# A change to a kernel

A Trainium2 kernel in raw Bass for eight cores. Each change is traced through the code before it is run; then its result is given, and at the end why.

## The inputs

From the reference program:

~~~python
kernel_name = 'mk_adaln_d2_jaxref_r8_e6a54d'
~~~

The reference program's inputs, by name, type and shape, before any split over the cores:

~~~text
L0_attn_x: float32 [8, 512, 128]
L0_attn_W_qkv: float32 [128, 384]
L0_attn_b_qkv: float32 [384]
L0_attn_W_out: float32 [128, 128]
L0_attn_b_out: float32 [128]
L0_ffn_gate_w: float32 [8, 128]
L0_ffn_rms_w: float32 [128]
L0_ffn_W1: float32 [8, 352, 128]
L0_ffn_W2: float32 [8, 352, 128]
L0_ffn_W3: float32 [8, 128, 352]
L0_c: float32 [8, 128]
L0_wmod: float32 [128, 768]
L1_attn_Wq: float32 [128, 128]
L1_attn_bq: float32 [128]
L1_attn_Wk: float32 [128, 128]
L1_attn_bk: float32 [128]
L1_attn_Wv: float32 [128, 1024]
L1_attn_bv: float32 [1024]
L1_attn_gamma: float32 [128]
L1_attn_beta: float32 [128]
L1_ffn_w_gate: float32 [352, 128]
L1_ffn_w_up: float32 [352, 128]
L1_ffn_w_down: float32 [128, 352]
L1_c: float32 [8, 128]
L1_wmod: float32 [128, 768]
~~~

## The kernel

This version passes the check below. Parts that the changes do not touch are left out, as marked.

~~~python
import math
from contextlib import ExitStack
import concourse.bass as bass
from concourse import mybir
F32 = mybir.dt.float32
F32R = mybir.dt.float32r
BF16 = mybir.dt.bfloat16
U32 = mybir.dt.uint32
ALU = mybir.AluOpType
ACT = mybir.ActivationFunctionType
AX = mybir.AxisListType
CORES = 8
P = 128
S, D = 512, 128
TB = S // P
E, DE = 8, 352
EH = E // 2
# ... lines 18 to 24 left out
HALVES = (range(0, TB // 2), range(TB // 2, TB))
BANK = 512
S_BANKS, T_BANKS = 3, 2
RING = S_BANKS + T_BANKS
class Attention:
    def __init__(self, name, heads, causal):
        self.name, self.heads, self.causal = name, heads, causal
        self.dk = D // heads
        self.rows = 2 + 3 * self.dk + (2 if causal else 0)
        self.block = 28 if causal else 64
        self.per = 4 if causal else 2
        assert self.rows <= self.block
        self.used = self.per * self.block
# ... lines 38 to 44 stand in the diff
        self.units = [[(0, 0)], [(1, 0)], [(2, 0), (3, 256)]] if causal else [[(k, 0)] for k in range(TB)]
        starts = [sum(self.width(v) for v in range(u)) for u in range(len(self.units))]
        self.starts, self.columns = starts, starts[-1] + self.width(len(self.units) - 1)
        self.place = {k: (u, starts[u] + c) for u, unit in enumerate(self.units) for k, c in unit}
    def keys(self, q):
        return P * (q + 1) if self.causal else S
    def first_query(self, k):
        return P * k if self.causal else 0
# ... lines 53 to 55 left out
    def tasks(self, early, between):
        order, behind, credit = list(early), [], 0.0
        given, cost = 1.2, {"T": 1.0, "PV": 0.5 if self.causal else 0.8, "OT": 1.0}
# ... lines 59 to 65 left out
        last = len(self.score_tiles) - 1
        for s in range(self.tiles):
            for n, tile in enumerate(self.score_tiles):
                order.append(("S", s, *tile))
# ... lines 70 to 81 left out
                        [("M", self.tiles - 1)] + self.merge(behind, self.second(self.tiles - 1)))
    def causal_tail(self, behind):
        s, g, last = self.tiles - 1, self.groups - 1, len(self.units) - 1
        turned = lambda u: [("T", s * self.per + i, u) for i in range(self.per)]
        before = [task for task in behind if task[0] == "T"]
# ... lines 87 to 113 left out
    def blocks(self, *half):
# ... lines 115 to 117 left out
        self.banks, self.count, self.ready, self.read, self.kinds = banks, len(read), ready, read, kinds
# ... lines 119 to 121 left out
class Slot:
    def __init__(self, slots, layer, *task):
        self.slots, self.n = next((s, s.number[layer, task]) for s in slots if task[0] in s.kinds)
        which = self.n % self.slots.count
        self.bank, self.read = self.slots.banks[:, which, :], self.slots.read[which]
    def wait_free(self, pe):
        wait(pe, self.read, self.n // self.slots.count)
    def made(self, instruction):
        instruction.then_inc(self.slots.ready, 1)
    def wait_ready(self, engine):
        engine.wait_ge(self.slots.ready, self.n + 1)
    def wait_read(self, engine):
        engine.wait_ge(self.read, self.n // self.slots.count + 1)
def columns(half):
    return slice(S // 2 * half, S // 2 * (half + 1))
def wait(engine, semaphore, value):
    if value > 0:
        engine.wait_ge(semaphore, value)
def wait_all(engine, waits):
    for semaphore, value in waits:
        engine.wait_ge(semaphore, value)
# ... lines 143 to 152 stand in the diff
    def keep(self, pe, bank, columns):
        pe.wait_ge(self.ready, 1)
        for first in range(0, columns, BANK):
            n = min(BANK, columns - first)
            self.nc.tensor.matmul(bank[:, 0:n], self.zeros[:, 0:P], self.zeros[:, 0:n], start=True, stop=True)
def spread(row, blocks=TB):
    return row.unsqueeze(1).broadcast_to([P, blocks, row.shape[-1]])
def moments(nc, steps, stats, mv, source, blocks):
    for t in blocks:
        last = nc.vector.bn_stats(stats[:, t, :], source(t))
    steps.then(last)
    for t in blocks:
        last = nc.vector.bn_aggr(mv[:, t, :], stats[:, t, :])
    steps.then(last)
def normalize(nc, out, source, mv, rstd, blocks):
    for t in blocks:
        last = nc.vector.tensor_scalar(out[:, t, :], source[:, t, :], mv[:, t, 0:1], rstd[:, t:t + 1],
                                       ALU.subtract, ALU.mult)
    return last
class Rstd:
    def __init__(self, nc, sem, name, power):
        self.nc, self.power = nc, power
        self.var_ready, self.rstd_ready = sem(f"{name}_var_ready"), sem(f"{name}_rstd_ready")
        self.asked = self.given = 0
    def ask(self, variance, eps):
# ... lines 178 to 183 stand in the diff
        self.given += 1
# ... lines 185 to 202 stand in the diff
WHOLES = 2.0 ** 23 + 8.0
class Quantizer:
    STEPS, SIZE = 8, 4
    def __init__(self, nc, sb, done, width):
        self.nc, self.done = nc, done
# ... lines 208 to 211 left out
    def wait_done(self, engine, use):
        engine.wait_ge(self.done, self.STEPS * (use + 1))
    def scalar(self, act, use, width):
        act.wait_ge(self.done, self.STEPS * use + self.SIZE)
        self.nc.scalar.activation(self.size[:, 0:width], self.z[:, 0:width], ACT.Abs, scale=LEAD)\
            .then_inc(self.done, 1)
    def vector(self, dve, use, n, out, x):
        v, width = self.nc.vector, x.shape[-1]
        blocks = width // FP4
        unit, inverse = self.unit[:, 0:blocks], self.inverse[:, 0:blocks]
        z, size = self.z[:, 0:width], self.size[:, 0:width]
        def split(a):
            return a.rearrange("p (n c) -> p n c", c=FP4)
        def each(a):
            return a.unsqueeze(2).broadcast_to([P, blocks, FP4])
        if n == self.SIZE:
            return
        wait(dve, self.done, self.STEPS * use + n)
        if n == 0:
            last = v.tensor_reduce(unit, split(x), AX.X, ALU.max, apply_absolute_value=True)
        if n == 1:
            last = v.tensor_scalar(unit, unit, 1.0 / 12.0, 0.5e-12, ALU.mult, ALU.max)
        if n == 2:
            last = v.reciprocal(inverse, unit)
        if n == 3:
            last = v.scalar_tensor_tensor(split(z), split(x), BELOW, each(inverse), ALU.mult, ALU.mult)
        if n == 5:
            last = v.scalar_tensor_tensor(z, size, WHOLES, z, ALU.max, ALU.add)
        if n == 6:
            last = v.scalar_tensor_tensor(z, size, WHOLES, z, ALU.max, ALU.subtract)
        if n == 7:
            last = v.scalar_tensor_tensor(split(out), split(z), -1.0, each(unit), ALU.mult, ALU.mult)
        last.then_inc(self.done, 1)
class AttentionPhase:
# ... lines 246 to 248 left out
        self.stats = sb(f"{name}_stats", [P, TB, 6])
        self.mv = sb(f"{name}_mv", [P, TB, 2])
        self.rstd = sb(f"{name}_rstd", [P, TB])
# ... lines 252 to 254 left out
        self.sem = {n: sem(f"{name}_{n}") for n in (
            "masked", "keys_ready", "hn_ready", "high_ready", "max_chain", "max_ready", "t_ready", "p_ready",
            "pv_ready", "ot_ready", "rec_ready")}
# ... lines 258 to 264 left out
        banks, last = self.shared["banks"], self.transposed(self.att.heads - self.att.per, 0)
# ... lines 266 to 272 left out
    def tensor(self, pe, kind, *k):
        nc, att, sh, w, sem = self.nc, self.att, self.shared, self.w, self.sem
        ident = sh["ident"]
        qs, hT, pt, pv = sh["qs"], sh["hT"], sh["pt"], sh["pv"]
        dk = att.dk
        if kind in self.KINDS:
# ... lines 279 to 285 left out
            if kind in ("QB", "KB"):
                if kind == "KB" and k[0] == 0:
                    sh["clock"].keep(pe, pv, att.keep["KB"])
                self.slot("HT", *k).wait_read(pe)
                wait_all(pe, w["qk_ready"])
            if kind in ("Q", "K"):
                if k[0] == 0:
                    sh["clock"].keep(pe, pv, att.keep[kind])
                for half in range(len(HALVES)):
                    self.slot(kind + "B", half).wait_read(pe)
# ... lines 296 to 317 left out
                last = nc.tensor.transpose(bank[:, t * P:(t + 1) * P], sh["hn"][:, t, :], ident[:, :])
# ... lines 319 to 335 left out
        if kind == "S":
            s, n, i = k
            self.slot("Q", s).wait_read(pe)
            h = s * att.per + i
            if i == att.per - 1:
                self.slot("K", s).wait_read(pe)
# ... lines 342 to 350 left out
        if kind == "T":
# ... lines 352 to 354 left out
            if h % att.per == 0 and u == 0:
                self.slot("M", s).wait_read(pe)
            bank, before = self.transposed_bank(n)
            wait(pe, sem["p_ready"], before)
# ... lines 359 to 363 left out
        if kind == "PV":
            g, kb = k
            if kb == 0:
                self.slot("V", 0).wait_read(pe)
                wait_all(pe, w["vaug_ready"])
                wait(pe, sem["ot_ready"], g)
# ... lines 370 to 403 left out
    def scalar(self, act, kind, *k):
        nc, att, sh, w, sem = self.nc, self.att, self.shared, self.w, self.sem
        if kind == "HT":
# ... lines 407 to 409 left out
            scale, bias = w["affine"]
# ... lines 411 to 441 left out
        if kind == "T":
# ... lines 443 to 446 left out
            if h % 4 == 0 and u == 0:
                wait(act, sem["pv_ready"], g - 1)
# ... lines 449 to 452 left out
        if kind == "PV" and k[1] == TB - 1:
# ... lines 454 to 457 left out
            for half in att.halves(g):
                part = slice(att.blocks(*half)[0] * P, (att.blocks(*half)[-1] + 1) * P)
                nc.scalar.activation(sh["ot"][:, part], sh["pv"][:, part], ACT.Copy).then_inc(sem["ot_ready"], 1)
        if kind == "P1":
# ... lines 462 to 464 left out
            nc.scalar.activation(sh["hT"][:, part], slot.bank[:, part], ACT.Copy).then_inc(slot.read, 1)
    def vector(self, dve, kind, *k):
        nc, att, sh, w, sem = self.nc, self.att, self.shared, self.w, self.sem
# ... lines 468 to 473 left out
        if kind in ("QB", "KB"):
            side = int(kind == "KB")
            dve.wait_ge(sem["high_ready"], len(HALVES) * (1 - side) + k[0] + 1)
# ... lines 477 to 480 left out
        if kind == "Q" and k[0] == 0:
# ... lines 482 to 484 left out
            nc.vector.tensor_scalar(qs[:, 0, :], slot.bank, w["q_rows"][:, 0:1], None, ALU.add).then_inc(slot.read, 1)
# ... lines 486 to 505 left out
        if kind == "MP":
            s = k[0]
            for tile in att.score_tiles:
                self.slot("S", s, *tile).wait_read(dve)
# ... lines 510 to 514 left out
            nc.vector.tensor_tensor(parts[:, :, :, 1], self.max[:, s, :, :], parts[:, :, :, 0].bitcast(F32),
                                    ALU.subtract).then_inc(sem["max_ready"], 1)
        if kind == "M":
            s = k[0]
            nc.vector.tensor_tensor(qs[:, s, :], qs[:, s, :].bitcast(F32), bank, ALU.add).then_inc(slot.read, 1)
        if kind == "OT":
            g = k[0]
            if att.causal:
                blocks = att.blocks(*k[1:])
# ... lines 524 to 538 left out
        if kind == "P2":
            wait_all(dve, w["x_biased"])
            part = slice(att.blocks(*k)[0], att.blocks(*k)[-1] + 1)
            nc.vector.tensor_tensor(sh["X"][:, part, :], sh["X"][:, part, :],
                                    bank.rearrange("p (t d) -> p t d", t=TB)[:, part], ALU.add).then_inc(slot.read, 1)
    def by_head(self, h, u):
        return h >= self.att.heads - 4 and u == len(self.att.units) - 1
    def gpsimd(self, pool, kind, *k):
        if kind == "T" and self.att.causal and self.by_head(*k):
            h, u = k
            start = self.att.starts[u]
            p = self.shared["pt"][:, h // 4 % 2, h % 4, start:start + self.att.width(u)]\
                .rearrange("p (k c) -> p k c", c=P)[:, 0:3:2, :]
            pool.wait_ge(self.sem["p_ready"], self.transposed(h, u) + 1)
            self.nc.gpsimd.affine_select(p, p, [[0, 2], [1, P]], ALU.is_ge, 0.0, base=0, channel_multiplier=-1)\
                .then_inc(self.sem["masked"], 1)
        if kind == "T" and self.att.causal and k[0] % 4 == 3:
            att, (h, u) = self.att, k
            g = h // 4
            if self.by_head(h, u):
                return
            pool.wait_ge(self.sem["p_ready"], self.transposed(h, u) + 1)
            for kb, c in att.units[u]:
                start = att.starts[u] + c
                p = self.shared["pt"][:, g % 2, :, start:start + P]
                self.nc.gpsimd.affine_select(p, p, [[0, 4], [1, P]], ALU.is_ge, 0.0, base=0, channel_multiplier=-1)\
                    .then_inc(self.sem["masked"], 1)
class MoePhase:
    def __init__(self, nc, sb, sem, shared, w):
# ... lines 568 to 575 stand in the diff
        self.y_high, self.y_low = sb("moe_y_high", [P, S], F32R), sb("moe_y_low", [P, S], F32R)
        self.logits = sb("moe_logits", [P, TB, E])
        self.best = sb("moe_best", [P, TB, 8])
        self.which = sb("moe_which", [P, TB, 8], U32)
        self.whichf = sb("moe_whichf", [P, TB, 2])
        self.gap, self.half = sb("moe_gap", [P, TB]), sb("moe_half", [P, TB])
        self.pair = sb("moe_pair", [P, TB, 2])
        self.hot = sb("moe_hot", [P, TB, 2, E])
        self.share = sb("moe_share", [P, TB, E])
# ... lines 585 to 603 stand in the diff
                n = 3 * e + c
                wait(pe, sem["hid_ready"], n - 2)
                col = e * DE + c * P
                for out, k in ((self.up, 0), (self.gate, 1)):
# ... lines 608 to 614 stand in the diff
        def finish(e):
            if e % EH == 0:
                pe.wait_ge(w["w3_scaled"], 3 if e == 0 else 6)
            pe.wait_ge(sem["hid_ready"], 3 * (e + 1))
            if e < E - 1:
                wait(pe, sem["down_read"], e)
            else:
                pe.wait_ge(fp4.read, 3)
            for t in range(TB):
                if e == E - 1 and t == TB // 2:
                    last.then_inc(sem["down_ready"], 1)
                    wait(pe, sem["down_read"], e)
                for c in range(3):
                    last = nc.tensor.matmul(self.down_bank(e, t)[:, t * D:(t + 1) * D],
                                            self.hid[0:CH[c], e % 2, c, t * P:(t + 1) * P],
# ... lines 630 to 640 stand in the diff
                                            w["router"][:, :], start=True, stop=True)
                last.then_inc(sem["routed"], 1)
            if e:
                finish(e - 1)
            if e in fp4.TURNS:
                fp4.tensor(pe, fp4.TURNS.index(e))
# ... lines 647 to 657 stand in the diff
                nc.scalar.activation(self.half[:, :], self.gap[:, :], ACT.Tanh, scale=0.5)\
                    .then_inc(sem["half_ready"], 1)
            for c in range(3):
                n = 3 * e + c
                act.wait_ge(sem["ug_ready"], n + 1)
                wait(act, sem["hid_ready"], n - 2)
                nc.scalar.activation(self.silu[0:CH[c], n % 3, :], self.up[0:CH[c], n % 3, :], ACT.Silu)\
                    .then_inc(sem["silu_ready"], 1)
                for weight, step in fp4.steps(n - 1):
                    if step == Quantizer.SIZE - 1:
                        fp4.sizes(act, weight)
# ... lines 669 to 699 stand in the diff
                                             self.misc[:, 0:TB * E].rearrange("p (t e) -> p t e", t=TB)))
            for t in blocks:
                last = nc.vector.max(self.best[:, t, :], self.logits[:, t, :])
            steps.then(last)
            nc.vector.tensor_tensor(self.gap[:, :], self.best[:, :, 1], self.best[:, :, 0], ALU.subtract)\
                .then_inc(sem["gap_ready"], 1)
            for t in blocks:
                last = nc.vector.max_index(self.which[:, t, :], self.best[:, t, :], self.logits[:, t, :])
            steps.then(last)
            steps.then(nc.vector.tensor_copy(self.whichf[:, :, :], self.which[:, :, 0:2]))
            for n in range(2):
                last = nc.vector.tensor_tensor(self.hot[:, :, n, :], spread(w["iota"][:, :]),
                                               self.whichf[:, :, n:n + 1].broadcast_to([P, TB, E]), ALU.is_equal)
            steps.then(last)
# ... lines 714 to 716 left out
            steps.then(nc.vector.tensor_tensor(self.hot[:, :, :, :], self.hot[:, :, :, :],
                                               self.pair[:, :, :].unsqueeze(3).broadcast_to([P, TB, 2, E]), ALU.mult))
            steps.then(nc.vector.tensor_tensor(self.share[:, :, :], self.hot[:, :, 0, :], self.hot[:, :, 1, :],
                                               ALU.add))
        def hidden(e, c):
            n = 3 * e + c
            dve.wait_ge(sem["silu_ready"], n + 1)
            if c == 0:
                wait(dve, sem["down_ready"], e - 1)
            nc.vector.tensor_tensor(self.hid[0:CH[c], e % 2, c, :], self.silu[0:CH[c], n % 3, :],
                                    self.gate[0:CH[c], n % 3, :], ALU.mult).then_inc(sem["hid_ready"], 1)
            for weight, step in fp4.steps(n):
                fp4.vector(dve, weight, step)
        def finish(e):
            if e == 0:
# ... lines 732 to 744 stand in the diff
            if e == 0:
                route()
# ... lines 747 to 760 stand in the diff
        pool.wait_ge(sem["gh_chain"], 1)
        nc.gpsimd.tensor_tensor(X[:, :, :], X[:, :, :], self.gh[:, :, :], ALU.add).then_inc(sem["x_gh_ready"], 1)
class Fp4Weights:
    NAMES = ("wg", "wu", "wd")
    def __init__(self, nc, sb, sem, shared, w, bank):
        self.nc, self.shared, self.w, self.bank = nc, shared, w, bank
        self.quantize = Quantizer(nc, lambda n, *a: sb("w4_" + n, *a), sem("w4_quantized"), 3 * D)
        self.turned, self.read = sem("w4_turned"), sem("w4_read")
# ... lines 769 to 771 left out
    def steps(self, chunk):
        n, piece = divmod(chunk - self.FIRST_CHUNK, len(self.PIECES))
        return [(n, step) for step in self.PIECES[piece]] if 0 <= n < len(self.NAMES) else []
    def vector(self, dve, n, step):
        raw = self.w[self.NAMES[n] + "_raw"]
        if n == 0 and step == 0:
            dve.wait_ge(self.w["raw_loaded"], 16 * 7)
        self.quantize.vector(dve, n, step, raw[:, :], raw[:, :])
    def tensor(self, pe, n):
        raw, ident = self.w[self.NAMES[n] + "_raw"], self.shared["ident"]
        self.quantize.wait_done(pe, n)
        wait(pe, self.read, n)
# ... lines 784 to 790 left out
        last.then_inc(self.turned, 1)
    def sizes(self, act, n):
        self.quantize.scalar(act, n, self.w[self.NAMES[n] + "_raw"].shape[-1])
    def scalar(self, act, n):
        w, bank = self.w[self.NAMES[n]], self.bank
        act.wait_ge(self.turned, n + 1)
        if n < 2:
            self.nc.scalar.activation(w[:, :], bank[:, 0:DE], ACT.Copy).then_inc(self.read, 1)
# ... lines 799 to 802 left out
class Fp4Phase:
# ... lines 804 to 810 left out
        self.stats = sb("f_stats", [P, TB, 6])
        self.mv = sb("f_mv", [P, TB, 2])
        self.rstd = sb("f_rstd", [P, TB])
        self.hn = sb("f_hn", [P, TB, D])
# ... lines 815 to 818 left out
        self.sem = {n: sem(f"f_{n}") for n in (
            "chain", "stored")}
    def slot(self, *task):
        return Slot(self.shared["slots"], "c", *task)
    def half(self, h):
        return range(self.HB * h, self.HB * (h + 1))
    def tensor(self, pe, kind, k, n=0):
        nc, w, sem, ident = self.nc, self.w, self.sem, self.shared["ident"]
# ... lines 827 to 829 left out
        bank = slot.bank
# ... lines 831 to 865 left out
        nc, sem = self.nc, self.sem
# ... lines 867 to 888 left out
    def wait_hidT(self, engine, k):
        if k >= self.HB:
            self.slot("DN", k // self.HB - 1).wait_ready(engine)
    NORM = 5
    def norm(self, dve, k, n):
        nc, w, X, blocks = self.nc, self.w, self.shared["X"], self.half(k)
        part = slice(blocks[0], blocks[-1] + 1)
        attn, mods = self.shared["attn"][:, part, :], w["mods"]
        done = self.sem["chain"]
        if n == 0:
            self.attention.slot("OT", k).wait_read(dve)
        else:
            dve.wait_ge(done, self.NORM * k + n)
# ... lines 902 to 914 left out
        if n == 4:
            w["rstd"].wait(dve, self.asked)
# ... lines 917 to 919 left out
        last.then_inc(done, 1)
    def vector(self, dve, kind, k, n=0):
        nc, w, sem, X = self.nc, self.w, self.sem, self.shared["X"]
        if kind == "F1" and n < self.NORM:
            self.norm(dve, k, n)
        elif kind == "F1":
            if n == self.NORM:
                dve.wait_ge(sem["chain"], self.NORM * (k + 1))
            flat = self.hn[:, self.HB * k:self.HB * (k + 1), :].rearrange("p t d -> p (t d)")
            self.quantize_x.vector(dve, k, n - self.NORM, flat, flat)
        if kind == "FQ":
            if n == 0:
                self.slot("GV", k).wait_read(dve)
            self.quantize_hid[k % self.HB].vector(dve, k // self.HB, n, self.hid[:, k, :], self.hid[:, k, :])
        if kind == "GV":
            slot = self.slot(kind, k)
            self.slot("GU", k).wait_read(dve)
            slot.wait_ready(dve)
            nc.vector.tensor_tensor(self.hid[:, k, :], self.silu[:, k, :], slot.bank[:, 0:DE], ALU.mult)\
                .then_inc(slot.read, 1)
        if kind == "TR" and k == TB - 1:
            slot = self.slot(kind, k)
            slot.wait_ready(dve)
            self.wait_hidT(dve, k)
            src = slot.bank[:, 0:3 * P].rearrange("p (c t) -> p c t", c=3)
            nc.vector.tensor_copy(self.hidT[:, k % 2, 0:2, :], src[:, 0:2, :])
            nc.vector.tensor_copy(self.hidT[0:CH[2], k % 2, 2, :], src[0:CH[2], 2, :]).then_inc(slot.read, 1)
        if kind == "X":
            slot = self.slot("DN", k)
            part = slice(self.HB * k, self.HB * (k + 1))
            slot.wait_ready(dve)
            nc.vector.tensor_tensor(X[:, part, :], X[:, part, :],
                                    slot.bank[:, 0:self.HB * D].rearrange("p (t d) -> p t d", d=D), ALU.add)\
                .then_inc(slot.read, 1)
    def gpsimd(self, pool, kind, k, n=0):
        if kind == "F1" and n == 3:
            part = slice(self.HB * k, self.HB * (k + 1))
            self.w["rstd"].gpsimd(pool, self.rstd[:, part], self.mv[:, part, 1])
# ... lines 958 to 964 left out
def adaln_two_layers(nc, i, out):
    L0, L1 = Attention("a", 16, True), Attention("c", 8, False)
    turned = [("HT", 0), ("HT", 1)]
# ... lines 968 to 978 left out
    at = a_tasks.index(("M", L0.tiles - 1)) + 1
# ... lines 980 to 985 left out
    at = c_tasks.index(("M", L1.tiles - 1)) + 1
# ... lines 987 to 994 left out
    for step in norm[1][4:]:
# ... lines 996 to 1001 left out
    with ExitStack() as ctx:
        def sb(n, shape, dt=F32):
            return ctx.enter_context(nc.sbuf_tensor(n, shape, dt))
        def sem(n):
            return ctx.enter_context(nc.semaphore(n))
        banks = ctx.enter_context(nc.psum_tensor("banks", [P, 8, BANK], F32))[:, :, :]
        layers = [("a", a_tasks), ("c", c_tasks)]
        slots = [Slots(banks[:, 0:S_BANKS, :], sem("scores_ready"), [sem(f"scores{n}_read") for n in range(S_BANKS)],
                       ("MC", "KB", "S", "GU", "GV", "TR"), layers),
                 Slots(banks[:, 6:8, :], sem("misc_ready"), [sem(f"misc{n}_read") for n in range(2)],
                       ("MOD", "HT", "QB", "Q", "K", "V", "M", "OT", "P1", "P2", "XT", "DN"), layers)]
        X = sb("X", [P, TB, D])
        sh = {
            "slots": slots, "banks": banks, "pv": banks[:, 5, :], "X": X,
            "ident": sb("ident", [P, P]), "identr": sb("identr", [P, P], F32R),
            "mask": sb("mask", [P, S]), "consts": sb("consts", [P, 2, P + S], BF16), "sums": sb("sums", [P, SUMS, S], BF16),
            "hn": sb("hn", [P, TB, D]), "hT": sb("hT", [P, S]),
            "parts": sb("parts", [P, 2, 2, S], F32R), "maxparts": sb("maxparts", [P, 2, TB, P], F32R),
# ... lines 1020 to 1026 left out
        mods = sb("mods", [P, 4, 3, D])
# ... lines 1028 to 1031 left out
        ready = {n: sem(f"{n}_ready") for n in
                 ("silu", "a_places", "c_places", "a_scaled", "c_scaled", "mods", "wo", "x_biased", "fold",
                  "a_zeros", "c_zeros", "mask_zeros", "consts_zeros", "c_heads", "raw_zeros", "high",
                  "low", "w3", "wd")}
# ... lines 1036 to 1053 left out
        C = AttentionPhase(nc, sb, sem, L1, dict(sh), c)
        with ExitStack() as until_moe:
# ... lines 1056 to 1067 left out
            with ExitStack() as second:
                def ssb(n, shape, dt=F32):
                    return second.enter_context(nc.sbuf_tensor(n, shape, dt))
                moe = MoePhase(nc, ssb, sem, sh, m)
# ... lines 1072 to 1075 left out
                fp4_weights = Fp4Weights(nc, ssb, sem, sh, f, moe.misc)
        C.shared["pt"] = sb("c_pt", [P, 2, 4, L1.columns])
        fp4 = Fp4Phase(nc, sb, sem, sh, f, C)
        FIRST, PLACES, SECOND, SMALL, RAW, C_FIRST, C_SECOND = 3, 4, 4, 3, 7, 4, 5
        a.update(ident_ready=[(loaded["first"], 16 * FIRST)], qk_ready=[(ready["a_scaled"], 2)],
                 places_ready=[(ready["a_places"], 1), (loaded["places"], 16 * PLACES)],
                 hot_ready=[(loaded["places"], 16 * PLACES)],
                 v_ready=[(loaded["second"], 16 * SECOND)], bv_ready=[(loaded["second"], 16 * SECOND)],
                 mask_ready=[(loaded["mask"], 16), (ready["mask_zeros"], 1)],
                 vaug_ready=[(ready["a_zeros"], 3)], maxparts_ready=[(ready["a_zeros"], 3)],
                 out_ready=[(ready["wo"], 1)], x_biased=[(ready["x_biased"], 1)],
                 affine=(modcol[:, 1:2], modcol[:, 0:1]), affine_ready=[])
        c.update(ident_ready=[], qk_ready=[(ready["c_scaled"], 2)], places_ready=[(ready["c_places"], 1)],
                 hot_ready=[(loaded["c_first"], 16 * C_FIRST)],
                 v_ready=[(ready["fold"], 2)], bv_ready=[(ready["fold"], 2)],
                 heads_ready=[(ready["c_heads"], 4)],
                 vaug_ready=[(ready["c_zeros"], 3)], maxparts_ready=[(ready["c_zeros"], 3)],
                 affine=(c["gamma"][:, 0:1], c["beta"][:, 0:1]), affine_ready=[(loaded["c_second"], 16 * C_SECOND)])
        m.update(small, mods=mods[:, 1], small_loaded=loaded["small"], SMALL=SMALL, low_ready=ready["low"],
                 w3_scaled=ready["w3"])
        f.update(raw_loaded=loaded["raw"], fp4_ready=fp4_weights.read, wd_scaled=ready["wd"], mods=mods[:, 3],
                 )
        column = lambda v: v.rearrange("(p a) -> p a", a=1)
        row = lambda v: v.rearrange("(a n) -> a n", a=1).broadcast_to([P, v.shape[0]])
        power_ready = sem("power_ready")
# ... lines 1101 to 1106 stand in the diff
                .then_inc(ready[f"{n}_scaled"], 1)
            engine.tensor_scalar(w["bqk"][:, 0:1], w["bqk"][:, 0:1], att.scale, None, ALU.mult)\
                .then_inc(ready[f"{n}_scaled"], 1)
        block = ctx.enter_context(nc.Block())
        @block.sync
        def _(sp):
            sp.dma_start(X[:, :, :], i["x"].rearrange("(t p) d -> p t d", p=P)).then_inc(loaded["x"], 16)
            for dst, src in ((a["wqk"][:, :, :], i["a_wqk"]), (a["bqk"][:, :], i["a_bqk"]),
                             (sh["ident"][:, :], i["ident"])):
# ... lines 1116 to 1139 left out
            x_updated.wait_read(sp)
# ... lines 1141 to 1152 left out
        def _(pool):
# ... lines 1154 to 1158 left out
            def low(pool, e):
                cols, raw = slice(e * DE, (e + 1) * DE), slice(e % EH * DE, (e % EH + 1) * DE)
                pool.wait_ge(ready["high"], e + 1)
                nc.gpsimd.tensor_tensor(m["low"][:, :, cols], m["raw"][:, :, raw],
                                        m["high"][:, :, cols].bitcast(F32), ALU.subtract).then_inc(ready["low"], 1)
# ... lines 1164 to 1177 left out
            x_updated.wait_read(pool)
# ... lines 1179 to 1182 left out
            for half in range(2):
                for k in range(3):
                    w3 = m["w3"][0:CH[k], k, half * EH:(half + 1) * EH, :]
                    gate = mods[0:CH[k], 1, 2, :].unsqueeze(1).broadcast_to([CH[k], EH, D])
                    nc.gpsimd.tensor_tensor(w3, w3, gate, ALU.mult).then_inc(ready["w3"], 1)
# ... lines 1188 to 1194 left out
            ones = sh["ident"][:, :].rearrange("p (t a c) -> p a t c", t=2, a=2)
            gate = mods[:, 2, 2, :].rearrange("p (r d) -> p r d", d=L1.dk)
            for t in range(2):
                nc.gpsimd.tensor_tensor(
                    c["heads"][:, :, :, t, 0:L1.dk],
                    ones[:, :, t, 0:L1.dk].unsqueeze(1).broadcast_to([P, 8, 2, L1.dk]),
                    gate.unsqueeze(2).broadcast_to([P, 8, 2, L1.dk]), ALU.mult).then_inc(ready["c_heads"], 1)
                nc.gpsimd.tensor_copy(c["heads"][:, :, :, t, L1.dk],
                                      ones[:, :, t, L1.dk].unsqueeze(1).broadcast_to([P, 8, 2]))\
                    .then_inc(ready["c_heads"], 1)
            pool.wait_ge(fp4_weights.read, 3)
# ... lines 1206 to 1215 stand in the diff
        @block.vector
        def _(dve):
            blocks = range(TB)
            dve.wait_ge(loaded["x"], 16)
            steps = Steps(dve, ln_chain)
            moments(nc, steps, A.stats, A.mv, lambda t: X[:, t, :], blocks)
            rstd.wait(dve, rstd.ask(A.mv[:, :, 1], 1e-5))
            for half in HALVES:
                normalize(nc, sh["hn"], X, A.mv, A.rstd, half).then_inc(A.sem["hn_ready"], 1)
            dve.wait_ge(loaded["first"], 16 * FIRST)
            scale_queries(nc.vector, a, L0, "a")
            for kind, *k in a_tasks:
                if kind == "MC":
                    slot = Slot(slots, "a", kind, *k)
# ... lines 1230 to 1236 left out
                elif kind == "GATES":
                    for n in range(4):
                        Slot(slots, "a", "MOD", n).wait_read(dve)
                    scales, gates, signs = mods[:, :, 1, :], mods[:, :, 2, :], sign[:, :, :]
                    nc.vector.tensor_scalar(scales, scales, 1.0, None, ALU.add).then_inc(ready["mods"], 1)
# ... lines 1242 to 1246 left out
                    nc.vector.tensor_tensor(gates, gates, signs, ALU.mult).then_inc(ready["mods"], 1)
                elif kind == "WO":
                    dve.wait_ge(ready["mods"], 2)
                    dve.wait_ge(loaded["second"], 16 * SECOND)
                    gate = mods[:, 0, 2, :]
                    nc.vector.tensor_tensor(a["wo"][:, :], a["wo"][:, :], gate, ALU.mult).then_inc(ready["wo"], 1)
                    nc.vector.tensor_tensor(a["bo"][:, :], a["bo"][:, :], gate, ALU.mult).then_inc(out_chain, 1)
                    dve.wait_ge(out_chain, 1)
                    nc.vector.tensor_tensor(X[:, :, :], X[:, :, :], spread(a["bo"][:, :]), ALU.add)\
                        .then_inc(ready["x_biased"], 1)
                else:
                    A.vector(dve, kind, *k)
            def later(dve, e):
                if e == 6:
                    dve.wait_ge(loaded["c_second"], 16 * C_SECOND)
# ... lines 1262 to 1277 stand in the diff
                (fp4 if kind in FP4_KINDS else C).vector(dve, kind, *k)
        def preload(n, function):
            nc.scalar.activation(preloaded[:, n:n + 1], power[:, 0:1], function)
        @block.scalar
        def _(act):
            def high(act, e):
                act.wait_ge(loaded["w12_second" if e >= EH else "w12_first"], 32)
                nc.scalar.activation(m["high"][:, :, e * DE:(e + 1) * DE],
                                     m["raw"][:, :, e % EH * DE:(e % EH + 1) * DE], ACT.Copy)\
# ... lines 1287 to 1296 left out
            for kind, *k in a_tasks:
                if kind == "HT":
                    Slot(slots, "a", "MC", 0).wait_read(act)
                if kind == "HIGH":
                    high(act, *k)
                elif kind == "MOD":
                    slot = Slot(slots, "a", kind, *k)
                    slot.wait_ready(act)
                    nc.scalar.activation(mods[:, k[0], :, :].rearrange("p k d -> p (k d)"), slot.bank[:, 0:3 * D],
                                         ACT.Copy).then_inc(slot.read, 1)
# ... lines 1307 to 1316 left out
        def _(pe):
            for kind, *k in a_tasks:
                if kind in ("MC", "MOD"):
# ... lines 1320 to 1327 left out
                    else:
                        n, half = divmod(k[0], 2)
# ... lines 1330 to 1340 left out
def kernel(**inputs):
# ... lines 1342 to 1380 left out
        at, part = np.arange(S), np.arange(S) % P // 32
# ... lines 1382 to 1394 left out
    later = np.triu(np.full((P, P), -1e30, np.float32), 1)
# ... lines 1396 to 1421 left out
~~~

## The check

Each version is built for the chip and then run in the instruction-level simulator with its race detector on. The run must end, and the outputs must be finite and agree with the reference within bounds. A version can fail by a data race, a semaphore race, a deadlock, NaN or inf, wrong values, a read of memory that it has not written, or a refusal by the build. The simulator fills memory that was never written with NaN and refuses most reads of bytes that still belong to an earlier tile.

## Change 1, to the kernel above

~~~diff
--- before.py
+++ after.py
@@ -38,7 +38,7 @@
         self.tiles = heads // self.per
         self.groups = heads // 4
         self.scale = 1.0 / math.sqrt(self.dk)
-        self.keep = {"HT": (22 if causal else 38) * BANK, "M": (3 if causal else 4) * BANK, "KB": (5 if causal else 2) * BANK, "K": 2 * BANK, "Q": BANK,
+        self.keep = {"HT": (22 if causal else 27) * BANK, "M": (3 if causal else 4) * BANK, "KB": (5 if causal else 2) * BANK, "K": 2 * BANK, "Q": BANK,
                      "S": [0] * self.tiles if causal else [2 * BANK, 0, 0, 0]}
         self.score_rows = [[(3, 0)], [(2, 0)], [(1, 0), (0, 256)]] if causal else [[(q, 0)] for q in reversed(range(TB))]
         self.score_tiles = [(n, i) for n in range(len(self.score_rows)) for i in range(self.per)]
@@ -143,10 +143,14 @@
 class Steps:
     def __init__(self, engine, semaphore):
         self.engine, self.semaphore, self.n = engine, semaphore, 0
-    def then(self, instruction):
+    def done(self, instruction):
         self.n += 1
         instruction.then_inc(self.semaphore, 1)
-        self.engine.wait_ge(self.semaphore, self.n)
+        return self.n
+    def wait(self, n):
+        self.engine.wait_ge(self.semaphore, n)
+    def then(self, instruction):
+        self.wait(self.done(instruction))
 class Clock:
     def __init__(self, nc, zeros, ready):
         self.nc, self.zeros, self.ready = nc, zeros, ready
@@ -178,6 +182,10 @@
         self.asked += 1
         self.nc.vector.tensor_scalar(variance, variance, eps, None, ALU.add).then_inc(self.var_ready, 1)
         return self.asked
+    def ask_mean(self, total, scale, eps):
+        self.asked += 1
+        self.nc.vector.tensor_scalar(total, total, scale, eps, ALU.mult, ALU.add).then_inc(self.var_ready, 1)
+        return self.asked
     def wait(self, dve, asked):
         dve.wait_ge(self.rstd_ready, asked)
     def gpsimd(self, pool, out, variance):
@@ -185,18 +193,18 @@
         pool.wait_ge(self.var_ready, self.given)
         self.nc.gpsimd.tensor_tensor(out, variance, self.power[:, 0:variance.shape[-1]], ALU.pow)\
             .then_inc(self.rstd_ready, 1)
-def modulated_norm(nc, dve, steps, rstds, out, source, stats, mv, rstd, mods, blocks):
-    moments(nc, steps, stats, mv, lambda t: source[:, t, :], blocks)
-    asked = rstds.ask(mv[:, blocks[0]:blocks[-1] + 1, 1], 1e-5)
+def centre(nc, steps, out, source, mv, mods, blocks):
     for t in blocks:
         last = nc.vector.scalar_tensor_tensor(out[:, t, :], source[:, t, :], mv[:, t, 0:1], mods[:, 1, :],
                                               ALU.subtract, ALU.mult)
-    steps.then(last)
-    rstds.wait(dve, asked)
+    return steps.done(last)
+def shift(nc, out, rstd, mods, blocks):
     for t in blocks:
         last = nc.vector.scalar_tensor_tensor(out[:, t, :], out[:, t, :], rstd[:, t:t + 1], mods[:, 0, :],
                                               ALU.mult, ALU.add)
     return last
+def span(half):
+    return slice(half[0], half[-1] + 1)
 LOWEST = -3.0e38
 BELOW = 1.0 - 2.0 ** -22
 LEAD = 2.0 ** 22 - 2.0
@@ -568,8 +576,9 @@
         self.nc, self.shared, self.w = nc, shared, w
         banks = shared["banks"]
         self.up, self.gate, self.down, self.misc = banks[:, 0:3, :], banks[:, 3:6, :], banks[:, 6, :], banks[:, 7, :]
-        self.stats = sb("moe_stats", [P, 2, TB, 6])
-        self.mv = sb("moe_mv", [P, 2, TB, 2])
+        self.stats = sb("moe_stats", [P, TB, 6])
+        self.mv = sb("moe_mv", [P, TB, 2])
+        self.squares = sb("moe_squares", [P, TB])
         self.rstd = sb("moe_rstd", [P, 2, TB])
         self.h = sb("moe_h", [P, TB, D])
         self.gh, self.yn, self.yT = shared["attn"], shared["hn"], shared["hT"]
@@ -585,19 +594,22 @@
         self.silu = sb("moe_silu", [P, 3, S])
         self.hid = sb("moe_hid", [P, 2, 3, S])
         self.sem = {n: sem(f"moe_{n}") for n in (
-            "chain", "h_ready", "yn_ready", "yT_ready", "y_high_ready", "y_low_ready", "turned", "routed",
+            "chain", "h_ready", "squares_ready", "yn_ready", "yT_ready", "y_high_ready", "y_low_ready", "turned", "routed",
             "gap_ready", "half_ready", "gh_chain", "x_gh_ready", "ug_ready", "silu_ready", "hid_ready",
-            "down_ready", "down_read")}
+            "down_ready", "down_read", "x_ready")}
+    def turned_bank(self, half):
+        return (self.misc, self.down)[half]
     def down_bank(self, e, t):
         return self.misc if e == E - 1 and t < TB // 2 else self.down
     def tensor(self, pe, fp4):
         nc, w, sem, ident = self.nc, self.w, self.sem, self.shared["ident"]
         keep, idle = self.shared["clock"].keep, self.shared["pv"]
-        keep(pe, idle, 34 * BANK)
-        for t in range(TB):
-            pe.wait_ge(sem["yn_ready"], 1 + t // 2)
-            last = nc.tensor.transpose(self.misc[:, t * P:(t + 1) * P], self.yn[:, t, :], ident[:, :])
-        last.then_inc(sem["turned"], 1)
+        keep(pe, idle, 20 * BANK)
+        for n, half in enumerate(HALVES):
+            pe.wait_ge(sem["yn_ready"], n + 1)
+            for t in half:
+                last = nc.tensor.transpose(self.turned_bank(n)[:, t * P:(t + 1) * P], self.yn[:, t, :], ident[:, :])
+            last.then_inc(sem["turned"], 1)
         def expert(e):
             pe.wait_ge(w["low_ready"], e + 1)
             for c in range(3):
@@ -608,7 +620,7 @@
                     for p, (weight, y) in enumerate(((w["high"], self.y_high), (w["low"], self.y_high),
                                                      (w["high"], self.y_low))):
                         if n == 0 and p == 2:
-                            pe.wait_ge(sem["y_low_ready"], 1)
+                            pe.wait_ge(sem["y_low_ready"], len(HALVES))
                         last = nc.tensor.matmul(out[0:CH[c], n % 3, :], weight[:, k, col:col + CH[c]], y[:, :],
                                                 start=p == 0, stop=p == 2)
                 last.then_inc(sem["ug_ready"], 1)
@@ -630,11 +642,11 @@
                                             w["w3"][0:CH[c], c, e, :], start=c == 0, stop=c == 2)
             last.then_inc(sem["down_ready"], 1)
         keep(pe, idle, 2 * BANK)
-        pe.wait_ge(sem["y_high_ready"], 1)
+        pe.wait_ge(sem["y_high_ready"], len(HALVES))
         for e in range(E):
             expert(e)
             if e == 0:
-                pe.wait_ge(sem["yT_ready"], 1)
+                pe.wait_ge(sem["yT_ready"], len(HALVES))
                 pe.wait_ge(w["small_loaded"], 16 * w["SMALL"])
                 for t in range(TB):
                     last = nc.tensor.matmul(self.misc[:, t * E:(t + 1) * E], self.yT[:, t * P:(t + 1) * P],
@@ -647,11 +659,18 @@
         finish(E - 1)
     def scalar(self, act, fp4, later):
         nc, w, sem = self.nc, self.w, self.sem
-        act.wait_ge(sem["turned"], 1)
+        for n, half in enumerate(HALVES):
+            act.wait_ge(sem["h_ready"], n + 1)
+            for t in half:
+                last = nc.scalar.activation(self.gh[:, t, :], self.h[:, t, :], ACT.Square,
+                                            accum_out=self.squares[:, t:t + 1])
+            last.then_inc(sem["squares_ready"], 1)
         act.wait_ge(w["small_loaded"], 16 * w["SMALL"])
-        nc.scalar.activation(self.y_high[:, :], self.misc, ACT.Copy, scale=w["rms"][:, 0:1])\
-            .then_inc(sem["y_high_ready"], 1)
-        nc.scalar.activation(self.yT[:, :], self.misc, ACT.Copy, scale=w["rms"][:, 0:1]).then_inc(sem["yT_ready"], 1)
+        for out, ready in ((self.y_high, "y_high_ready"), (self.yT, "yT_ready")):
+            for n in range(len(HALVES)):
+                act.wait_ge(sem["turned"], n + 1)
+                nc.scalar.activation(out[:, columns(n)], self.turned_bank(n)[:, columns(n)], ACT.Copy,
+                                     scale=w["rms"][:, 0:1]).then_inc(sem[ready], 1)
         for e in range(E):
             if e == 1:
                 act.wait_ge(sem["gap_ready"], 1)
@@ -669,31 +688,39 @@
             later(act, e)
             if e in fp4.TURNS:
                 fp4.scalar(act, fp4.TURNS.index(e))
-    def vector(self, dve, fp4, later):
+    def vector(self, dve, fp4, later, after):
         nc, w, sem, X = self.nc, self.w, self.sem, self.shared["X"]
         mods = w["mods"]
         steps = Steps(dve, sem["chain"])
         blocks = range(TB)
-        modulated_norm(nc, dve, steps, w["rstd"], self.h, X, self.stats[:, 0], self.mv[:, 0], self.rstd[:, 0], mods,
-                       blocks).then_inc(sem["h_ready"], 1)
-        dve.wait_ge(sem["h_ready"], 1)
+        stats, mv, rstd = self.stats, self.mv, self.rstd
         asked = []
-        for half in HALVES:
-            moments(nc, steps, self.stats[:, 1], self.mv[:, 1], lambda t: self.h[:, t, :], half)
-            mean, variance = (self.mv[:, 1, half[0]:half[-1] + 1, n] for n in range(2))
-            steps.then(nc.vector.tensor_tensor(mean, mean, mean, ALU.mult))
-            steps.then(nc.vector.tensor_tensor(variance, variance, mean, ALU.add))
-            asked.append(w["rstd"].ask(variance, 1e-6))
+        for half, updated in zip(HALVES, w["x_updated"]):
+            updated.wait_read(dve)
+            moments(nc, steps, stats, mv, lambda t: X[:, t, :], half)
+            asked.append(w["rstd"].ask(mv[:, span(half), 1], 1e-5))
+        dve.wait_ge(w["mods_ready"], 2)
+        centred = [centre(nc, steps, self.h, X, mv, mods, half) for half in HALVES]
+        for half, n, step in zip(HALVES, asked, centred):
+            steps.wait(step)
+            w["rstd"].wait(dve, n)
+            shift(nc, self.h, rstd[:, 0], mods, half).then_inc(sem["h_ready"], 1)
+        asked = []
+        for n, half in enumerate(HALVES):
+            dve.wait_ge(sem["squares_ready"], n + 1)
+            asked.append(w["rstd"].ask_mean(self.squares[:, span(half)], 1.0 / D, 1e-6))
         for half, n in zip(HALVES, asked):
             w["rstd"].wait(dve, n)
             for t in half:
-                last = nc.vector.tensor_scalar(self.yn[:, t, :], self.h[:, t, :], self.rstd[:, 1, t:t + 1], None,
+                last = nc.vector.tensor_scalar(self.yn[:, t, :], self.h[:, t, :], rstd[:, 1, t:t + 1], None,
                                                ALU.mult)
             last.then_inc(sem["yn_ready"], 1)
-        dve.wait_ge(sem["y_high_ready"], 1)
-        dve.wait_ge(sem["yT_ready"], 1)
-        nc.vector.tensor_tensor(self.y_low[:, :], self.yT[:, :], self.y_high[:, :].bitcast(F32), ALU.subtract)\
-            .then_inc(sem["y_low_ready"], 1)
+        for n, half in enumerate(HALVES):
+            dve.wait_ge(sem["y_high_ready"], n + 1)
+            cols = columns(n)
+            nc.vector.scalar_tensor_tensor(self.y_low[:, cols], self.turned_bank(n)[:, cols], w["rms"][:, 0:1],
+                                           self.y_high[:, cols].bitcast(F32), ALU.mult, ALU.subtract)\
+                .then_inc(sem["y_low_ready"], 1)
         def route():
             dve.wait_ge(sem["routed"], 1)
             steps.then(nc.vector.tensor_copy(self.logits[:, :, :],
@@ -732,13 +759,19 @@
                 dve.wait_ge(sem["x_gh_ready"], 1)
             dve.wait_ge(sem["down_ready"], e + 1)
             for t in range(TB):
-                if e == E - 1 and t == TB // 2:
-                    dve.wait_ge(sem["down_ready"], e + 2)
                 y = self.down_bank(e, t)[:, t * D:(t + 1) * D]
                 last = nc.vector.scalar_tensor_tensor(X[:, t, :], y, self.share[:, t, e:e + 1], X[:, t, :],
                                                       ALU.mult, ALU.add)
             last.then_inc(sem["down_read"], 1)
             dve.wait_ge(sem["down_read"], e + 1)
+        def last_half(n):
+            dve.wait_ge(sem["down_ready"], E + n)
+            if n == 0:
+                dve.wait_ge(sem["down_read"], E - 1)
+            for t in HALVES[n]:
+                last = nc.vector.scalar_tensor_tensor(X[:, t, :], self.down_bank(E - 1, t)[:, t * D:(t + 1) * D],
+                                                      self.share[:, t, E - 1:E], X[:, t, :], ALU.mult, ALU.add)
+            last.then_inc(sem["x_ready"], 1)
         for e in range(E):
             for c in range(3):
                 hidden(e, c)
@@ -747,14 +780,16 @@
             later(dve, e)
             if e:
                 finish(e - 1)
-        finish(E - 1)
+        for n in range(len(HALVES)):
+            last_half(n)
+            after(n)
     def gpsimd(self, pool):
         nc, sem, X, mods = self.nc, self.sem, self.shared["X"], self.w["mods"]
-        self.w["rstd"].gpsimd(pool, self.rstd[:, 0, :], self.mv[:, 0, :, 1])
         for half in HALVES:
-            part = slice(half[0], half[-1] + 1)
-            self.w["rstd"].gpsimd(pool, self.rstd[:, 1, part], self.mv[:, 1, part, 1])
-        pool.wait_ge(sem["y_low_ready"], 1)
+            self.w["rstd"].gpsimd(pool, self.rstd[:, 0, span(half)], self.mv[:, span(half), 1])
+        for half in HALVES:
+            self.w["rstd"].gpsimd(pool, self.rstd[:, 1, span(half)], self.squares[:, span(half)])
+        pool.wait_ge(sem["y_low_ready"], len(HALVES))
         pool.wait_ge(self.w["mods_ready"], 2)
         nc.gpsimd.tensor_tensor(self.gh[:, :, :], self.h[:, :, :], spread(mods[:, 2, :]), ALU.mult)\
             .then_inc(sem["gh_chain"], 1)
@@ -1101,6 +1136,7 @@
         rstd = Rstd(nc, sem, "rstd", power)
         m["rstd"] = f["rstd"] = rstd
         m["mods_ready"] = ready["mods"]
+        m["x_updated"] = [Slot(slots, "a", "P2", n) for n in range(len(HALVES))]
         x_updated = Slot(slots, "a", "P2", 1)
         def scale_queries(engine, w, att, n):
             engine.tensor_scalar(w["wqk"][:, 0, :], w["wqk"][:, 0, :], att.scale, None, ALU.mult)\
@@ -1206,10 +1242,8 @@
             nc.gpsimd.tensor_tensor(f["wd"][:, 0:2, :], f["wd"][:, 0:2, :], spread(mods[:, 3, 2, :], 2), ALU.mult)
             nc.gpsimd.tensor_tensor(f["wd"][0:CH[2], 2, :], f["wd"][0:CH[2], 2, :], mods[0:CH[2], 3, 2, :], ALU.mult)\
                 .then_inc(ready["wd"], 1)
-            rstd.gpsimd(pool, C.rstd[:, :], C.mv[:, :, 1])
-            for half in HALVES:
-                part = slice(half[0], half[-1] + 1)
-                rstd.gpsimd(pool, C.rstd[:, part], C.mv[:, part, 1])
+            for half in 2 * HALVES:
+                rstd.gpsimd(pool, C.rstd[:, span(half)], C.mv[:, span(half), 1])
             for kind, *k in c_tasks:
                 if kind in FP4_KINDS:
                     fp4.gpsimd(pool, kind, *k)
@@ -1262,16 +1296,20 @@
                     for w, wide in ((c["wv"], wv_wide), (c["bv"], bv_wide)):
                         nc.vector.tensor_reduce(w[:, :], wide[:, :].rearrange("p (n k) -> p n k", k=8), AX.X, ALU.add)\
                             .then_inc(ready["fold"], 1)
-            x_updated.wait_read(dve)
-            dve.wait_ge(ready["mods"], 2)
-            moe.vector(dve, fp4_weights, later)
-            hn = sh["hn"]
-            steps.then(modulated_norm(nc, dve, steps, rstd, hn, X, C.stats, C.mv, C.rstd, mods[:, 2], blocks))
-            asked = []
-            for half in HALVES:
+            hn, first_asked, second_asked = sh["hn"], [], []
+            def first_moments(n):
+                half = HALVES[n]
+                dve.wait_ge(moe.sem["x_ready"], n + 1)
+                moments(nc, steps, C.stats, C.mv, lambda t: X[:, t, :], half)
+                first_asked.append(rstd.ask(C.mv[:, span(half), 1], 1e-5))
+            moe.vector(dve, fp4_weights, later, first_moments)
+            for half, n in zip(HALVES, first_asked):
+                steps.wait(centre(nc, steps, hn, X, C.mv, mods[:, 2], half))
+                rstd.wait(dve, n)
+                steps.then(shift(nc, hn, C.rstd, mods[:, 2], half))
                 moments(nc, steps, C.stats, C.mv, lambda t: hn[:, t, :], half)
-                asked.append(rstd.ask(C.mv[:, half[0]:half[-1] + 1, 1], 1e-5))
-            for half, n in zip(HALVES, asked):
+                second_asked.append(rstd.ask(C.mv[:, span(half), 1], 1e-5))
+            for half, n in zip(HALVES, second_asked):
                 rstd.wait(dve, n)
                 normalize(nc, hn, hn, C.mv, C.rstd, half).then_inc(C.sem["hn_ready"], 1)
             for kind, *k in c_tasks:
~~~

### Trace

1. Hunks in order.
- `keep["HT"]`: 38 to 27 banks' worth of idle columns for layer c.
- `Steps`: gains `done` and `wait`; `then` is built from them.
- `Rstd.ask_mean`: in-place `tensor_scalar`, increments `var_ready`.
- `modulated_norm`: replaced by `centre`, `shift` and `span`.
- MoE tiles: `moe_stats` and `moe_mv` lose a dimension; `moe_squares` [P, TB] is added.
- Semaphores: `squares_ready` and `x_ready` are added.
- `turned_bank`: half 0 in bank 7, half 1 in bank 6.
- PE: transposes count `turned` per half; waits on `y_high_ready`, `yT_ready` and `y_low_ready` become 2.
- ACT: squares with `accum_out`, then four PSUM reads.
- DVE: norms split by halves, `y_low` read from PSUM, `last_half` and `after` added.
- Pool: four rstd operations in the MoE, four for C.
- `m["x_updated"]` is added, a list of two slots.
- Block body: `first_moments` and the C norms.

2. Rstd counts. After A's ask, the MoE asks four times: `mv` half 0, `mv` half 1, `squares` half 0, `squares` half 1. Pool's MoE body runs `rstd[:, 0, span(half)]` twice, then `rstd[:, 1, span(half)]` twice, in that order. C asks half 0 and half 1 in `first_moments`, then half 0 and half 1 in the loop. Pool's `2 * HALVES` repeats the tuple, giving h0, h1, h0, h1. Operands and numbers pair up. The shape passed is [P, 2], so `shape[-1]` is 2.

3. Can Pool and DVE block each other at C? Pool first waits for `fp4_weights.read` 3. DVE blocks only at `rstd.wait(dve, n)`, after both `last_half` calls, so it has already supplied what expert 7 needs. Nothing in the printed lines closes a cycle. Where Pool calls the MoE body is left out.

4. First norm. `updated.wait_read(dve)` for P2 0 precedes the moments of X blocks 0 and 1; P2 1 precedes blocks 2 and 3. `moments` waits after stats and after aggregation, so `ask` and `centre` read finished means. `ask` changes column 1 and `centre` reads column 0. The removed outer `dve.wait_ge(ready["mods"], 2)` reappears as `w["mods_ready"]` before `centre`, the first reader of mods. Steps n and n+1 are each waited for before their `shift`.

5. Is the arithmetic the same? `centre` gives (x-mean)*scale, and `shift` multiplies by rstd and adds the shift row, as before. The second norm formerly used variance plus mean squared; now it is sum(h²)/128 + 1e-6. These agree. The constants in `ask_mean` are immediates.

6. Squares. ACT waits `h_ready` n+1, writes `gh[:, t, :]` and accumulates into one column. Could `gh`, which is the shared `attn`, still have a reader? `h_ready` follows both P2 reads; P2 is the projection after the attention output was transposed on PE, and PE matmuls complete in order. The P1 transposes' exact lines are left out. DVE waits `squares_ready` before scaling the sums. Pool writes `gh` only after `y_low_ready` 2, which follows `squares_ready` 2 in DVE's waits. DVE's read of `h` for `yn` also follows `squares_ready`, hence `h_ready`: the same-engine hazard is covered by a semaphore.

7. Bank 6 at the transposes. Slots put P2 0 and P2 1 on banks 6 and 7, having consecutive numbers if no other kind sits between them. PE waits `yn_ready`, issued after DVE waited for both P2 reads, so both banks have been read. Whether a layer-a misc task follows P2 is in omitted lines. Separate banks also keep PE's half-1 transposes away from ACT's half-0 read.

8. Bank reuse afterwards. Expert 0 waits for `y_low_ready` 2, and both `y_high_ready` increments come first. The router writes bank 7 after `yT_ready` 2. `finish(0)` writes bank 6 later in PE's order. All eight halves' reads are therefore finished before either bank is overwritten.

9. `y_low`. The instruction has one PSUM tensor, one SBUF pointer scalar and one SBUF tensor, legal by the one-PSUM-input rule under the Trainium skill's "PSUM — Partial Sum Buffer". `rms` is loaded before ACT's `small_loaded` wait, and DVE inherits that through `y_high_ready`. All operands start at partition 0. The output remains the F32R tile.

10. Do ACT and DVE meet in one bank? ACT reads 7, 6 for `y_high`, then 7, 6 for `yT`. After `y_high_ready` 1, DVE reads 7; after 2, it reads 6. No wait orders DVE's bank-7 read against ACT's `yT` half 0, nor DVE's bank-6 read against `yT` half 1. By the skill's VectorE table, 256 PSUM columns take about (120+256)/0.96 = 392 ns; the ACT read between takes about (172+256)/1.2 = 357 ns. Overlap is plausible. The same PSUM page says two engines reading one bank and quadrant collide on silicon, so this is a genuine hardware hazard. As a memory race it has no writer, so whichever order occurs the bytes are unchanged. Whether the check's conflict rule covers two reads is not settled by the printed code. This point stays open.

11. Last expert. PE's seven earlier `finish` calls raise `down_ready` to 7; the t == 2 increment makes 8 = E; the last makes 9 = E+1. `last_half(0)` waits 8 and `last_half(1)` waits 9, with banks 7 and 6 in turn. PE waits `down_read` 7 before bank 6, and `finish(6)` supplies the seventh. The removed eighth `down_read` has no printed waiter.

12. `first_moments(n)` waits `x_ready` n+1 before reading X. `last_half(1)` writes other blocks. In C, `steps.wait(centre(...))`, the rstd wait and `steps.then(shift(...))` order `hn`, `mv` and Pool's reuse of `C.rstd`. C's PE work, its `HT` keep apart, waits for `hn_ready`, after every MoE PSUM read by DVE.

13. Idle matmuls. `keep` writes bank 5, also gate slot 2. C's reduced `HT` keep comes after PE waited `hid_ready` 24, so gate reads are over. Fewer trips only change timing. SBUF shrinks slightly overall, as the halved tiles outweigh `squares`.

14. Weighing. Counts, operand legality and ordering with every writer close. The riskiest new access is DVE's `y_low` read of `turned_bank(n)`: its data are covered by `dve.wait_ge(sem["y_high_ready"], n + 1)`, while its meeting with ACT's `yT` read is uncovered but read against read. A pass is expected, with a bank conflict as the main alternative.

Verdict before the run: it passes the check (chance of passing: 66 in 100).

### Result

The version failed with a data race.

~~~text
PsumBankConflict: PSUM bank conflict (core 0): Activation READ(banks) and the earlier DVE READ(banks) both use PSUM bank 7, partitions 0-31, and nothing orders them: the earlier instruction is DVE instruction #214 and engine Activation is only synchronized with DVE instructions through #213.
Prior Instruction I-534 : DVE TensorScalarPtr wait:S[moe_y_high_ready]>=1 out=[dt.float32r@moe_y_low_set:[[512, 128], [1, 256]]] in=[dt.float32@banks_set+3584:[[4096, 128], [1, 256]], dt.float32@rms_set:[[1, 128], [1, 1]], dt.float32@moe_y_high_set:[[512, 128], [1, 256]]] op0=AluOpType.mult reverse0=False op1=AluOpType.subtract reverse1=False apply_transpose=False is_tensor_scalar_addr=False is_scalar_tensor_tensor=True is_tensor_tensor_scan=False negate_second_output=False  update:S[moe_y_low_ready]++1
Current Instruction I-1255 : ACT Activation wait:S[moe_turned]>=1 out=[dt.float32@hT_set:[[512, 128], [1, 256]]] in=[dt.float32@banks_set+3584:[[4096, 128], [1, 256]], 0, dt.float32@rms_set:[[1, 128], [1, 1]], 0] func=ActivationFunctionType.Copy  update:S[moe_yT_ready]++1
~~~

## Trying a fix

Step 10 found this overlap: I-534, DVE instruction #214, reads bank 7 for `y_low`, and I-1255 reads it for `yT` after only `moe_turned` 1. Bank 6 has the same gap. Waiting for `y_low_ready` n+1 before each `yT` read closes both without delaying `y_low`.

~~~diff
--- before.py
+++ after.py
@@ -667,7 +667,7 @@
             last.then_inc(sem["squares_ready"], 1)
         act.wait_ge(w["small_loaded"], 16 * w["SMALL"])
-        for out, ready in ((self.y_high, "y_high_ready"), (self.yT, "yT_ready")):
+        for out, ready, before in ((self.y_high, "y_high_ready", "turned"), (self.yT, "yT_ready", "y_low_ready")):
             for n in range(len(HALVES)):
-                act.wait_ge(sem["turned"], n + 1)
+                act.wait_ge(sem[before], n + 1)
                 nc.scalar.activation(out[:, columns(n)], self.turned_bank(n)[:, columns(n)], ACT.Copy,
                                      scale=w["rms"][:, 0:1]).then_inc(sem[ready], 1)
~~~

DVE raises `y_low_ready` once per half after `y_high_ready` alone, so ACT's new waits for 1 and 2 close no cycle and order both banks' reads. ACT's `y_high` pass has already waited for both `turned` counts. PE still waits for `yT_ready` 2 before the router writes bank 7. No space or total changes. The remaining risk is a second fault that this one hid, in the split norms or in omitted lines. Chance of passing: 88 in 100.

The patched version passed the check.

The run confirms that ordering each `yT` read after `y_low_ready` n+1 removes the reported conflict and that no further fault showed; the patched version was not run on a chip. The patch cures the fault. It gives up the chance for ACT's `yT` read of a half to come before or alongside DVE's `y_low` read of it. No run tested the bank 6 wait alone.

## Why change 1 failed

The message gives the checker's rule: two engines' accesses to one bank and partition group need an order, even when both are reads. The Trainium skill's "PSUM — Partial Sum Buffer" measured ScalarE-read against VectorE-read as a collision, with error status 1004 and mostly wrong data. On a chip the values read are therefore at risk whenever the two reads overlap. Before the change, DVE subtracted from `self.yT[:, :]` in SBUF, so ACT alone read the bank there.

The trace in hindsight. Step 10 worked out a plausible overlap and cited the page's collision rule, then set it aside with "As a memory race it has no writer, so whichever order occurs the bytes are unchanged". As a reason for safety that sentence is false: the same page says colliding readers mostly get wrong data. Step 14 repeated it as "read against read" and forecast a pass. The page also says "reads against reads included", so the missing order was enough to expect a fault before the run.

The removed DVE lines showed the change of kind: DVE waited for both `y_high_ready` and `yT_ready` and then took its operand from SBUF. The new lines drop the `yT_ready` wait and take the operand from the bank.

Step 8's "All eight halves' reads" is miscounted: `y_high`, `yT` and `y_low` over two halves make six. Its conclusion about bank reuse stands.

To carry over. When a change adds or moves an engine's access to a PSUM bank, as when an operand moves from an SBUF copy to the bank itself, list every other engine's access to the same bank and 32-partition quadrant, reads included. Require an order for each such pair, for example by one wait or by a chain of waits.
